# A change to a kernel

A Trainium2 kernel in raw Bass. Each change is traced through the code before it is run; then its result is given, and at the end why.

## The inputs

The reference program's inputs, by name, type and shape:

~~~text
x: float32 [4, 256, 160]
ctx_2048: float32 [4, 1601, 256]
fside_S_0: float32 [256]
L0_xattn_W_q: float32 [160, 160]
L0_xattn_W_k: float32 [256, 160]
L0_xattn_W_v: float32 [256, 160]
L0_xattn_W_k_ip: float32 [256, 160]
L0_xattn_W_v_ip: float32 [256, 160]
L0_xattn_W_out: float32 [160, 160]
L0_xattn_b_out: float32 [160]
~~~

## The kernel

This version passes the check below. Parts that the changes do not touch are left out, as marked.

~~~python
from contextlib import ExitStack
import concourse.bass as bass
from concourse import mybir
ALU = mybir.AluOpType
ACT = mybir.ActivationFunctionType
F16 = mybir.dt.float16
F32 = mybir.dt.float32
AX = mybir.AxisListType
P = 128
LN2 = 0.6931471805599453
EPS = 1e-12
SEM_SCALE = 0.5
X_SCALE = 64.0
K_SCALE = 32.0
HEADS = 20
IP = 4
DH = 8
def xattn(nc, x, xT, ctx, ctxT, smask, Wq, Wk, Wv, Wkip, Wvip, Wout, bout, ip_tokens, ident, bdk_mask, bdv_mask, out):
    B, S, C = x.shape
    T = ctx.shape[1] - IP
    E = ctx.shape[2]
    NE = E // P
    NH = S // P
    BH = B * HEADS
    MG = 2
    CG = C // MG
    HG = HEADS // MG
    SOFT = DH ** -0.5
    Q_SCALE = 32.0 * SOFT
    S_SCALE = 2.0 ** -10
    P_SHIFT = 14 * LN2
    NT = (T + P - 1) // P
    TAIL = T - (NT - 1) * P
    G0 = (NT - 1) // 2 * P + TAIL
    GM = (T + 1) // 2
    MC = 400
    G1_FIRST = T - GM
    UNITS = (NT + 3) // 4
    KROWS = 3 * DH
    KR = KROWS + 2
    assert (NT - 1) % 4 == 0 and 2 * MC - 1 == GM and G0 >= GM and T - G0 == (NT - 1) // 2 * P
    def slot_token(slot):
        if slot == NT - 1:
            return (NT - 1) // 2 * P, TAIL
        u, k = divmod(slot, 4)
        return (2 * u + k, 0)[0] * P if k < 2 else G0 + (2 * u + k - 2) * P, P
    def slot_column(slot):
        t0, n = slot_token(slot)
        return (0, t0, n) if slot == NT - 1 or slot % 4 < 2 else (1, t0 - G1_FIRST, n)
    CG_IP = E
    CG_ONE = E + IP
    CG_V = CG_ONE + 2
    W_AUG = CG_V + DH
    W_RES = W_AUG - E
    k_dram = nc.dram_tensor("k_stacked", (3, BH * DH, T), F16).ap()
    q_dram = nc.dram_tensor("q_stacked", (3, BH * DH, S), F16).ap()
    with ExitStack() as st:
        def sb(name, shape, dt):
            return st.enter_context(nc.sbuf_tensor(name, shape, dt))
        def psum(name, shape, dt):
            return st.enter_context(nc.psum_tensor(name, shape, dt))
        def sem(name):
            return st.enter_context(nc.semaphore(name))
        ctx_parts = sb("ctx_parts", [P, B, 2, NT, CG_V], F16)
        v_parts = sb("v_parts", [P, 2, NT, B * C], F16)
# ... lines 66 to 71 left out
        x_sb = sb("x_sb", [P, B * NH, C], F32)
        ip_scores = sb("ip_scores", [P, B, HEADS, NH, IP], F32)
        ip_values = sb("ip_values", [HEADS * IP, B * C], F32)
        heads_out = sb("heads_out", [P, BH, NH, W_RES], F32)
        sem_sq = sb("sem_sq", [P, BH, NH], F32)
        half_pow = sb("half_pow", [P, HEADS * NH], F32)
        k_sb = sb("k_sb", [P, 2, G0 + G0 % 2], F16)
        q_sb = sb("q_sb", [P, 2, S], F16)
        q_max = sb("q_max", [P, S], F16)
        max_cols = sb("max_cols", [P, NH, P], F16)
        aug = sb("aug", [P, 2, 2, NT, W_AUG], F16)
        p_hi = sb("p_hi", [P, 2, NT, S], F16)
        p_lo = sb("p_lo", [P, 2, NT, S], F16)
        p_32 = sb("p_32", [P, NT, S], F32)
# ... lines 86 to 106 left out
        w_in = sem("w_in")
        x_in = sem("x_in")
        ip_in = sem("ip_in")
        wkv_in = [sem("wk_in"), sem("wv_in")]
        c_in = [[sem(f"c_in{b}_{h}") for h in range(2)] for b in range(B)]
        cT_in = [[sem(f"cT_in{b}_{c}") for c in range(2)] for b in range(B)]
        init = sem("init")
        pro_pe = sem("pro_pe")
        pro_act = sem("pro_act")
        pro_dve = sem("pro_dve")
        pro_pool = sem("pro_pool")
        pool_init = sem("pool_init")
        dve_init = sem("dve_init")
# ... lines 120 to 125 left out
        kq_in = [sem(f"kq_in{i}") for i in range(2)]
# ... lines 127 to 132 left out
        exps = sem("exps")
        lo_dve = sem("lo_dve")
        lo_pool = sem("lo_pool")
# ... lines 136 to 143 left out
        def view(tensor, start, shape, dt):
            flat = tensor[0:shape[0]]
            size = shape[1] * shape[2] * (2 if dt == F32 else 1)
            flat = flat.rearrange("p a b c -> p (a b c)") if len(flat.shape) == 4 else flat.rearrange("p a b c d -> p (a b c d)")
            part = flat[:, start:start + size]
            part = part.bitcast(F32) if dt == F32 else part
            return part.rearrange("p (a b) -> p a b", a=shape[1])
        TALL = T + IP
        W_SCALE = 64.0
        PART = NE * TALL
# ... lines 154 to 181 left out
        N_WIN = 6
        V_PER = 3
        V_USES = (NT + V_PER - 1) // V_PER
        K_USES = 2 * MG
        ORDER = """in_cols 0 0, in_cols 0 1, in_ip, in_x, w 0, cols 0 0, cols 0 1, in_cols 1 0, in_cols 1 1, in_rows 0 0,
            k 0 0, w 1, copies, k 0 1, k 0 2, in_consts, norms, ipk, k 0 3, in_rows 0 1, ipv 0, ipv 1, cols 1 0, unit 0, blocks, out_k 0 0, out_k 0 1,
            q 0, v 0 0, in_cols 2 0, cols 1 1, v 0 1, scale 0 1, rows 0 0, q 1, out_q 0,
            v 0 2, in_rows 1 0, v 0 3, unit 1, v 0 4, rows 0 1, out_q 1, in_cols 2 1, in_residual, in_head 0,
            k 1 0, ips 0, v 1 0, in_rows 1 1, k 1 1, cols 2 0, ips 1, rows 1 0, scale 1 1, v 1 1, in_head 1, k 1 2, v 1 2, cols 2 1, rows 1 1, m 0 0,
            out_k 1 0, in_cols 3 0, k 1 3, v 1 3, out_k 1 1, v 1 4, unit 2, in_rows 2 0, in_cols 3 1,
            k 2 0, v 2 0, k 2 1, cols 3 0, rows 2 0, scale 2 1, m 0 1, v 2 1, in_rows 2 1, k 2 2, v 2 2, m 0 2, out_k 2 0,
            cols 3 1, rows 2 1, k 2 3, v 2 3, m 0 3, in_rows 3 0, out_k 2 1, v 2 4, unit 3, in_rows 3 1, in_aug 0,
            k 3 0, turn 0, v 3 0, k 3 1, m 1 0, rows 3 0, scale 3 1, v 3 1, k 3 2, m 1 1, rows 3 1, v 3 2, out_k 3 0,
            k 3 3, m 1 2, out_k 3 1, in_aug 1, v 3 3, s 0, m 1 3, s 1, v 3 4, s 2, s 3, turn 1"""
        ORDER = [tuple(int(w) if w.isdigit() else w for w in step.split()) for step in ORDER.split(",")]
        def tally(order):
            return {name: i + 1 for i, name in enumerate(order)}
        def share(*kinds):
            return tally([step for step in ORDER if step[0] in kinds])
        PE_AT = share("k", "v", "norms", "ipk", "ipv", "q", "ips")
        ACT_AT = share("w", "cols", "rows", "k", "v", "q", "ips")
        DVE_AT = share("w", "cols", "scale", "k", "v", "unit", "norms", "ipk", "ipv", "blocks", "q")
        POOL_AT = share("rows")
        V_LAST = V_USES - 1
        def v_use(i):
            s0 = V_PER * i
            k = min(V_PER, NT - s0)
            rows = P if s0 + k < NT else TAIL
            assert rows == P or k == 1
            return s0, k, rows, val_ps[i % 2][0:rows, 0:k * (C + IP)].rearrange("p (s c) -> p s c", s=k)
        AUG_SLOTS = (slice(0, 6), slice(6, NT))
        ROWS_OF = (slice(0, 6), slice(6, NT))
        POST_AT = tally(["den", "eps", "guard", "rden", "dots", "fused", "fmax", "shifted", "fsum", "rsum", "masked",
                         "probs", "text", "probsT", "oT", "y"])
        POST_DVE = len(POST_AT)
        POST_OWN = POST_AT["text"]
        POST_END = POST_DVE * B + POST_OWN
        LATE = 2
        def unit_slots(u):
            return (4 * u, min(4, NT - 4 * u), P if u < UNITS - 1 else TAIL)
        def lo_unit(engine, u, par):
            s0, k, rows = unit_slots(u)
            return engine.tensor_tensor(p_lo[0:rows, par, s0:s0 + k, :], p_32[0:rows, s0:s0 + k, :],
                                        p_hi[0:rows, par, s0:s0 + k, :], ALU.subtract)
        def rows_pieces(b, h):
            full = slice(ROWS_OF[h].start, min(ROWS_OF[h].stop, NT - 1))
            return [(slice(0, P), full)] + ([(slice(0, TAIL), slice(NT - 1, NT))] if h == 1 else [])
        def post_base(k):
            return POST_DVE * (B - 1) + POST_OWN if isinstance(k, int) and k == B else k * POST_DVE
        @block.sync
        def _(sp):
            def head_load(n, par):
                for g in range(2):
                    cols = slice(0, G0) if g == 0 else slice(G1_FIRST, T)
                    w = G0 if g == 0 else GM
                    sp.dma_start(k_sb[64 * g:64 * g + KROWS, par, 0:w],
                                 k_dram[:, bass.ds(n * DH, DH), cols]).then_inc(kq_in[par], 16)
                    sp.dma_start(q_sb[64 * g:64 * g + KROWS, par, :],
                                 q_dram[:, bass.ds(n * DH, DH), :]).then_inc(kq_in[par], 16)
            def aug_load(b, par):
                for i, slots in enumerate(AUG_SLOTS):
                    for part in range(2):
                        sp.dma_start(aug[:, par, part, slots, 0:CG_V],
                                     ctx_parts[:, bass.ds(b, 1), part, slots, :].rearrange("p o s c -> p (o s) c")
                                     ).then_inc(aug_in[par][i], 16)
            def rows_load(b, h):
                if b:
                    sp.wait_ge(pro_pool, POOL_AT["rows", b - 1, h])
                elif h == 0:
                    sp.wait_ge(pro_act, ACT_AT["w", 0])
                for s in range(NT)[ROWS_OF[h]][::2]:
                    t0, n = slot_token(s)
                    if n == P:
                        sp.dma_start(c_rows[:, s:s + 2, :], ctx[b, t0:t0 + 2 * P, :].rearrange("(s p) c -> p s c", p=P)
                                     ).then_inc(c_in[b][h], 16)
                    else:
                        sp.dma_start(c_rows[0:n, s, :], ctx[b, t0:t0 + n, :]).then_inc(c_in[b][h], 16)
            def columns_load(b, c):
                if b:
                    sp.wait_ge(pro_dve, DVE_AT["cols", b - 1, c])
                cols = slice(c * 2 * MC, 2 * MC if c == 0 else TALL)
                sp.dma_start(cT_raw[:, :, cols], ctxT[b].rearrange("(e p) t -> p e t", p=P)[:, :, cols]
                             ).then_inc(cT_in[b][c], 16)
            def keys_store(b, mg):
                sp.wait_ge(pro_dve, DVE_AT["k", b, 2 + mg])
                row = b * C + mg * CG
                for r, part in enumerate([kh, kl, kh]):
                    sp.dma_start(k_dram[r, row:row + CG, :], part[:, mg, 0:T]).then_inc(k_out[mg], 16)
            def queries_store(mg):
                sp.wait_ge(pro_dve, DVE_AT["q", mg])
                for r, part in enumerate([qh, qh, ql]):
                    sp.dma_start(q_dram[r].rearrange("(b g c) s -> c g b s", b=B, g=MG)[:, mg, :, :],
                                 part[:, mg, :].rearrange("c (b s) -> c b s", b=B)).then_inc(q_out, 16)
            def residual_load():
                sp.wait_ge(q_out, 16 * 3 * MG)
                sp.dma_start(x_sb[:], x.rearrange("b (h p) c -> p (b h) c", p=P)).then_inc(x_in, 16)
            def first_head_load(n):
                if n == 0:
                    for mg in range(MG):
                        sp.wait_ge(k_out[mg], 16 * 3)
                    sp.wait_ge(q_out, 16 * 3 * MG)
                    sp.wait_ge(pool_init, 2)
                head_load(n, n)
            def first_aug_load(par):
                if par == 0:
                    sp.wait_ge(pro_dve, DVE_AT["cols", B - 1, 1])
                else:
                    for mg in range(MG):
                        sp.wait_ge(k_out[mg], 16 * 3 * B)
                aug_load(0, par)
            def ip_weights_load():
                sp.dma_start(wkip_sb, Wkip.rearrange("(e p) n -> p e n", p=P)).then_inc(ip_in, 16)
                sp.dma_start(wvip_sb, Wvip.rearrange("(e p) n -> p e n", p=P)).then_inc(ip_in, 16)
            def queries_load():
                sp.dma_start(xT_sb, xT.rearrange("(g c) t -> c g t", g=MG)).then_inc(q_in, 16)
                sp.dma_start(wq_sb, Wq.rearrange("(g c) n -> c g n", g=MG)).then_inc(q_in, 16)
            def constants_load():
                sp.dma_start(bdk_mask_sb[:], bdk_mask).then_inc(w_in, 16)
                sp.dma_start(bdv_mask_sb[:], bdv_mask).then_inc(w_in, 16)
                sp.dma_start(ident32[:], ident).then_inc(w_in, 16)
                sp.dma_start(wout_sb[:], Wout.rearrange("(g c) n -> c g n", g=MG)).then_inc(w_in, 16)
                sp.dma_start(bout_sb[:], bout.rearrange("(o c) -> o c", o=1)).then_inc(w_in, 16)
                sp.dma_start(smask_sb[:], smask).then_inc(w_in, 16)
            parts = {"in_ip": ip_weights_load, "in_x": queries_load, "in_consts": constants_load, "in_rows": rows_load, "in_cols": columns_load, "out_k": keys_store, "out_q": queries_store,
                     "in_residual": residual_load, "in_head": first_head_load, "in_aug": first_aug_load}
            for name in ORDER:
                if name[0] in parts:
                    parts[name[0]](*name[1:])
            sp.wait_ge(scores, UNITS)
            head_load(2, 0)
            def step(n, par):
                sp.wait_ge(scores, UNITS * (n + 2))
                head_load(n + 3, 1 - par)
            with sp.Fori(0, B - 1) as b:
                with sp.Fori(0, HEADS // 2 - 1) as j:
# ... lines 317 to 332 left out
        def _(pool):
            nc.gpsimd.memset(ctx_parts[:, :, :, NT - 1, 0:CG_ONE], 0.0)
            nc.gpsimd.memset(v_parts[:, :, NT - 1, :], 0.0)
            nc.gpsimd.memset(q_sb[:], 0.0)
            nc.gpsimd.memset(max_cols[:], 0.0)
            nc.gpsimd.memset(half_pow[:], -0.5)
            nc.gpsimd.memset(ctx_parts[:, :, 0, :, CG_ONE:CG_ONE + 1], X_SCALE)
            nc.gpsimd.memset(ctx_parts[:, :, 0, :, CG_ONE + 1:CG_V], 0.0)
            nc.gpsimd.memset(ctx_parts[:, :, 1, :, CG_ONE:CG_V], 0.0).then_inc(pool_init, 1)
            pool.wait_ge(pro_dve, DVE_AT["norms",])
            pool.wait_ge(pool_init, 1)
            nc.gpsimd.tensor_tensor(ip_rn[:], ip_n2[:], half_pow[:, 0:B * IP], ALU.pow).then_inc(pool_ip, 1)
            pool.wait_ge(pool_ip, 1)
            nc.gpsimd.tensor_tensor(ip_unit[:], ip_cols[:], ip_rn[:].unsqueeze(1).to_broadcast([P, NE, B * IP]),
                                    ALU.mult).then_inc(pool_ip, 1)
            def rows_lo(b, h):
                pool.wait_ge(pro_act, ACT_AT["rows", b, h])
                for p_, slots in rows_pieces(b, h):
                    last = nc.gpsimd.tensor_tensor(ctx_parts[p_, b, 1, slots, 0:E], c_rows[p_, slots, :],
                                                   ctx_parts[p_, b, 0, slots, 0:E], ALU.subtract)
                return last
            for name in ORDER:
                if name == ("k", 1, 0):
                    pool.wait_ge(pro_pe, PE_AT["q", 1])
                    nc.gpsimd.memset(k_sb[:], -K_SCALE * 32.0).then_inc(pool_init, 1)
                if name[0] == "rows":
                    rows_lo(*name[1:]).then_inc(pro_pool, 1)
            def values_of(m, par):
                nc.gpsimd.tensor_copy(aug[:, par, :, :, CG_V:W_AUG],
                                      v_parts[:, :, :, bass.ds(m * DH, DH)]).then_inc(v_cols, 1)
            def lo_parts(m, par):
                for u in (1, 3):
                    pool.wait_ge(exps, UNITS * m + (u + 1))
                    lo_unit(nc.gpsimd, u, par).then_inc(lo_pool, 1)
            def head(m, par, between=lambda: None):
                pool.wait_ge(val_done[1], m - 1)
                values_of(m, par)
                between()
                lo_parts(m, par)
            def post_pow(k, heads):
                g0, g1 = heads.start * NH, heads.stop * NH
                pool.wait_ge(post_dve, post_base(k) + POST_AT["guard"])
                nc.gpsimd.tensor_tensor(rnorm[:].rearrange("p h n -> p (h n)")[:, g0:g1],
                                        guard[:].rearrange("p h n -> p (h n)")[:, g0:g1],
                                        half_pow[:, g0:g1], ALU.pow).then_inc(post_pool, 1)
            def post_values(b):
                nc.gpsimd.tensor_copy(ip_values_b[:], ip_values[:, bass.ds(b * C, C)]).then_inc(post_ipv, 1)
            pool.wait_ge(pro_dve, DVE_AT["cols", B - 1, 1])
            values_of(0, 0)
            pool.wait_ge(pro_pe, PE_AT["v", B - 1, V_LAST])
            lo_parts(0, 0)
            for mg in range(MG):
                pool.wait_ge(k_out[mg], 16 * 3 * B)
            values_of(1, 1)
            lo_parts(1, 1)
            with pool.Fori(0, B - 1) as b:
                with pool.Fori(0, HEADS // 2 - 1) as j:
                    m = b * HEADS + j * 2 + 2
                    head(m, 0)
                    head(m + 1, 1)
                m = b * HEADS + HEADS
                head(m, 0)
# ... lines 395 to 405 left out
        def _(act):
            act.dma_start(wk_raw, Wk.rearrange("(e p) n -> p e n", p=P)).then_inc(wkv_in[0], 16)
            act.dma_start(wv_raw, Wv.rearrange("(e p) n -> p e n", p=P)).then_inc(wkv_in[1], 16)
            act.dma_start(ip_cols[:], ip_tokens.rearrange("(e p) t -> p e t", p=P)).then_inc(ip_in, 16)
            def weights_hi(i):
                act.wait_ge(wkv_in[i], 16)
                if i == 0:
                    return nc.scalar.activation(wk_sb[:, 0], wk_raw, ACT.Copy, scale=W_SCALE)
                for par in range(2):
                    last = nc.scalar.activation(wv_sb[:, par, 0, :, 0:C], wv_raw, ACT.Copy, scale=W_SCALE)
                return last
            def columns_hi(b, c):
                act.wait_ge(cT_in[b][c], 16)
                if b >= 2:
                    act.wait_ge(pro_pe, PE_AT["v", b - 2, V_LAST])
                cols = slice(c * 2 * MC, 2 * MC if c == 0 else TALL)
                return nc.scalar.activation(cT[b % 2][0][:, :, cols], cT_raw[:, :, cols], ACT.Copy, scale=X_SCALE)
# ... lines 423 to 437 left out
            def key_hi(b, i):
                c, mg = divmod(i, MG)
                act.wait_ge(pro_pe, PE_AT["k", b, i])
                if b >= 1 and c == 0:
                    act.wait_ge(k_out[mg], 16 * 3 * b)
                return nc.scalar.activation(kh[:, mg, 2 * MC * c:2 * MC * (c + 1)].rearrange("p (a t) -> p a t", a=2),
                                            sc_ps[mg][0:CG, :, 0:MC], ACT.Copy, scale=K_SCALE / (X_SCALE * W_SCALE))
            def value_hi(b, i):
                s0, k, rows, src = v_use(i)
                act.wait_ge(pro_pe, PE_AT["v", b, i])
                if (b, i) == (0, 0):
                    act.wait_ge(pro_dve, DVE_AT["w", 1])
                nc.scalar.activation(v_parts[0:rows, 0, s0:s0 + k, b * C:(b + 1) * C], src[:, :, 0:C], ACT.Copy,
                                     scale=1.0 / W_SCALE)
                return nc.scalar.activation(ctx_parts[0:rows, b, 0, s0:s0 + k, CG_IP:CG_ONE], src[:, :, C:C + IP],
                                            ACT.Copy, scale=1.0 / W_SCALE)
            def queries_hi(mg):
                act.wait_ge(pro_pe, PE_AT["q", mg])
                src = sc_ps[mg][0:CG, :, :].rearrange("c a t -> c (a t)")
                nc.scalar.activation(qT_sb[:, mg, :], src, ACT.Copy)
                return nc.scalar.activation(qh[:, mg, :], src, ACT.Copy, scale=Q_SCALE)
            def ip_scores_out(i):
                act.wait_ge(pro_pe, PE_AT["ips", i])
                for b in (2 * i, 2 * i + 1):
                    c0 = (b % 2) * NH * HEADS * IP
                    last = nc.scalar.activation(
                        ip_scores[:, b, :, :, :], max_ps[:, i, c0:c0 + NH * HEADS * IP].rearrange(
                            "p (a h i) -> p h a i", a=NH, h=HEADS), ACT.Copy, scale=SOFT)
                return last
            def exp_unit(m, u, par, first=False):
                act.wait_ge(scores, UNITS * m + (u + 1))
                if not first:
                    if u % 2 == 0:
                        act.wait_ge(lo_dve, 2 * m - 2 + (u // 2 + 1))
                    else:
                        act.wait_ge(lo_pool, 2 * m - 2 + (u // 2 + 1))
                s0, k, rows = unit_slots(u)
                src = sc_ps[u % 2][0:rows, :, :].rearrange("p a t -> p (a t)")[:, 0:k * S]
                nc.scalar.activation(p_32[0:rows, s0:s0 + k, :].rearrange("p s q -> p (s q)"), src, ACT.Exp,
                                     bias=P_SHIFT, scale=S_SCALE)
                nc.scalar.activation(p_hi[0:rows, par, s0:s0 + k, :].rearrange("p s q -> p (s q)"), src, ACT.Exp,
                                     bias=P_SHIFT, scale=S_SCALE).then_inc(exps, 1)
            def read_values(n, half):
                act.wait_ge(val_done[half], n + 1)
                nc.scalar.activation(val_ps[half][:, 0:E], val_ps[half][:, 0:E], ACT.Square,
                                     accum_out=sem_sq[:, bass.ds(n, 1), half])
                nc.scalar.activation(heads_out[:, bass.ds(n, 1), half, :].rearrange("p o c -> p (o c)"),
                                     val_ps[half][:, E:W_AUG], ACT.Copy).then_inc(val_read[half], 1)
            def post_exp(k, heads=range(HEADS)):
                act.wait_ge(post_dve, post_base(k) + POST_AT["shifted"])
                part = fused[:, heads.start:heads.stop].rearrange("p h n i -> p (h n i)")
                nc.scalar.activation(part, part, ACT.Exp).then_inc(post_act, 1)
            def store(b):
                act.wait_ge(post_dve, post_base(b + 1) if not isinstance(b, int) else POST_END)
                act.dma_start(out[bass.ds(b, 1), :, :].rearrange("o (h p) c -> p (o h) c", p=P),
                              x_sb[:, bass.ds(b * NH, NH), :]).then_inc(y_out, 16)
            def step(n, par, has_next=True, post_b=None):
                if has_next:
                    act.wait_ge(val_done[1], n)
                    exp_unit(n + 1, 0, 1 - par)
                if post_b is not None:
                    post_exp(*post_b)
                if has_next:
                    exp_unit(n + 1, 1, 1 - par)
                    exp_unit(n + 1, 2, 1 - par)
                read_values(n, 0)
                if has_next:
                    exp_unit(n + 1, 3, 1 - par)
                read_values(n, 1)
# ... lines 507 to 537 left out
        def _(dve):
            def weights_lo(i):
                dve.wait_ge(pro_act, ACT_AT["w", i])
                targets = [(wk_sb[:, 1], wk_raw, wk_sb[:, 0])] if i == 0 else [
                    (wv_sb[:, par, 1, :, 0:C], wv_raw, wv_sb[:, par, 0, :, 0:C]) for par in range(2)]
                for out_, raw, hi in targets:
                    last = nc.vector.scalar_tensor_tensor(out=out_, in0=raw, scalar=W_SCALE, in1=hi, op0=ALU.mult,
                                                          op1=ALU.subtract)
                return last
            def rows_scale(b, h):
                dve.wait_ge(c_in[b][h], 16 * len(range(NT)[ROWS_OF[h]][::2]))
                for p_, slots in rows_pieces(b, h):
                    last = nc.vector.tensor_scalar(c_rows[p_, slots, :], c_rows[p_, slots, :], X_SCALE, None, ALU.mult)
                return last
            def columns_lo(b, c):
                dve.wait_ge(pro_act, ACT_AT["cols", b, c])
                cols = slice(c * 2 * MC, 2 * MC if c == 0 else TALL)
                return nc.vector.scalar_tensor_tensor(out=cT[b % 2][1][:, :, cols], in0=cT_raw[:, :, cols],
                                                      scalar=X_SCALE, in1=cT[b % 2][0][:, :, cols], op0=ALU.mult,
                                                      op1=ALU.subtract)
            def key_lo(b, i):
                c, mg = divmod(i, MG)
                dve.wait_ge(pro_act, ACT_AT["k", b, i])
                cols = slice(2 * MC * c, 2 * MC * (c + 1))
                return nc.vector.scalar_tensor_tensor(
                    out=kl[:, mg, cols].rearrange("p (a t) -> p a t", a=2), in0=sc_ps[mg][0:CG, :, 0:MC],
                    scalar=K_SCALE / (X_SCALE * W_SCALE), in1=kh[:, mg, cols].rearrange("p (a t) -> p a t", a=2),
                    op0=ALU.mult, op1=ALU.subtract)
            def value_lo(b, i):
                s0, k, rows, src = v_use(i)
                dve.wait_ge(pro_act, ACT_AT["v", b, i])
                nc.vector.scalar_tensor_tensor(
                    out=v_parts[0:rows, 1, s0:s0 + k, b * C:(b + 1) * C], in0=src[:, :, 0:C], scalar=1.0 / W_SCALE,
                    in1=v_parts[0:rows, 0, s0:s0 + k, b * C:(b + 1) * C], op0=ALU.mult, op1=ALU.subtract)
                return nc.vector.scalar_tensor_tensor(
                    out=ctx_parts[0:rows, b, 1, s0:s0 + k, CG_IP:CG_ONE], in0=src[:, :, C:C + IP],
                    scalar=1.0 / W_SCALE, in1=ctx_parts[0:rows, b, 0, s0:s0 + k, CG_IP:CG_ONE], op0=ALU.mult,
                    op1=ALU.subtract)
# ... lines 576 to 586 left out
            def norms():
                dve.wait_ge(pro_pe, PE_AT["norms",])
                return nc.vector.tensor_scalar(ip_n2[:], max_ps[:, 0, 0:B * IP], EPS * EPS, None, ALU.max)
            def ip_keys():
                dve.wait_ge(pro_pe, PE_AT["ipk",])
                return nc.vector.tensor_copy(kipT[:], max_ps[0:CG, 1, 0:MG * B * IP].rearrange("p (g i) -> p g i", g=MG))
            def ip_values_out(i):
                dve.wait_ge(pro_pe, PE_AT["ipv", i])
                for b in (2 * i, 2 * i + 1):
                    last = nc.vector.tensor_tensor(ip_values[:, b * C:(b + 1) * C],
                                                   val_ps[i][0:HEADS * IP, (b % 2) * C:(b % 2 + 1) * C],
                                                   bdv_mask_sb[:], ALU.mult)
                return last
            def blocks():
                dve.wait_ge(pro_dve, DVE_AT["ipk",])
                for g in range(MG):
                    last = nc.vector.tensor_tensor(
                        bdk[:, g], kipT[:, g, :].rearrange("p (b i) -> p b i", b=B).unsqueeze(2).to_broadcast(
                            [CG, B, HG, IP]),
                        bdk_mask_sb[:].unsqueeze(1).unsqueeze(3).to_broadcast([CG, B, HG, IP]), ALU.mult)
                return last
            def queries_lo(mg):
                dve.wait_ge(pro_act, ACT_AT["q", mg])
                return nc.vector.scalar_tensor_tensor(
                    out=ql[:, mg, :], in0=sc_ps[mg][0:CG, :, :].rearrange("c a t -> c (a t)"), scalar=Q_SCALE,
                    in1=qh[:, mg, :], op0=ALU.mult, op1=ALU.subtract)
            def chunk_max(m, c):
                dve.wait_ge(max_scores, 4 * m + (c + 1))
                nc.vector.tensor_reduce(mx[:, c // 2, c % 2:c % 2 + 1], max_ps[:, :, 0:MC], AX.XY,
                                        ALU.max).then_inc(max_free, 1)
            part_cols = max_cols[:].rearrange("p n (g c) -> p n g c", g=2)
            def max_parts_out(m):
                dve.wait_ge(max_free, 5 * m + 4)
                nc.vector.tensor_tensor(mx1[:], mx[:, :, 0], mx[:, :, 1], ALU.max).then_inc(max_one, 1)
                dve.wait_ge(max_one, m + 1)
                nc.vector.tensor_scalar(part_cols[:, :, :, KROWS], mx1[:].unsqueeze(2).to_broadcast([P, NH, 2]),
                                        S_SCALE, None, ALU.mult).then_inc(max_parts, 1)
                dve.wait_ge(max_parts, 2 * m + 1)
                nc.vector.scalar_tensor_tensor(out=part_cols[:, :, :, KROWS + 1],
                                               in0=mx1[:].unsqueeze(2).to_broadcast([P, NH, 2]), scalar=S_SCALE,
                                               in1=part_cols[:, :, :, KROWS], op0=ALU.mult,
                                               op1=ALU.subtract).then_inc(max_parts, 1)
            def max_to_rows(m, par, first=False):
                dve.wait_ge(max_rows, m + 1)
                if not first:
                    dve.wait_ge(scores, UNITS * m)
                nc.vector.tensor_tensor(q_max[:], q_sb[:, par, :], max_ps[:, 0, 0:S], ALU.add).then_inc(max_free, 1)
            def lo_parts(m, u, par):
                dve.wait_ge(exps, UNITS * m + (u + 1))
                lo_unit(nc.vector, u, par).then_inc(lo_dve, 1)
            def post_step(k, name, instruction):
                instruction.then_inc(post_dve, 1)
                dve.wait_ge(post_dve, post_base(k) + POST_AT[name])
            def post_norms(k, b, heads=range(HEADS)):
                h0, h = heads.start, len(heads)
                def flat(t):
                    return t[:, h0:h0 + h].rearrange("p h n -> p (h n)")
# ... lines 644 to 658 left out
                def over_ip(t):
                    return t[:, h0:h0 + h].rearrange("p h n -> p (h n)").unsqueeze(2).to_broadcast([P, h * NH, IP])
# ... lines 661 to 691 left out
            def post_copy(k, b, count, name, out_, in_):
                dve.wait_ge(post_pe, 3 * b + count)
                post_step(k, name, nc.vector.tensor_copy(out_, in_))
            def post_probsT(k, b):
                post_copy(k, b, 1, "probsT", probsT[:].rearrange("p n s -> p (n s)"), post_ps[0:HEADS * IP, 0:S])
            def post_oT(k, b):
                post_copy(k, b, 2, "oT", oT[0:CG].rearrange("p g s -> p (g s)"), post_ps[0:CG, 0:MG * S])
            def post_y(k, b):
                x_rows = x_sb[:, bass.ds(b * NH, NH), :].rearrange("p n c -> p (n c)")
                dve.wait_ge(post_pe, 3 * b + 3)
                post_step(k, "y", nc.vector.tensor_tensor(x_rows, post_ps[:, 0:NH * C], x_rows, ALU.add))
            def step(n, par, maxima=True, post=None):
                post = post or {}
                def place(name):
                    post.get(name, lambda: None)()
                if maxima:
                    chunk_max(n + 2, 0)
                place("first")
                lo_parts(n + 1, 0, 1 - par)
                if maxima:
                    chunk_max(n + 2, 1)
                    chunk_max(n + 2, 2)
                place("middle")
                lo_parts(n + 1, 2, 1 - par)
                if maxima:
                    chunk_max(n + 2, 3)
                    max_parts_out(n + 2)
                    place("turn")
                    max_to_rows(n + 2, par)
                place("last")
            nc.vector.memset(ones_sb[:], 1.0).then_inc(dve_init, 1)
            parts = {"w": weights_lo, "cols": columns_lo, "scale": rows_scale, "k": key_lo, "v": value_lo,
                     "unit": unit_columns, "norms": norms, "ipk": ip_keys, "ipv": ip_values_out, "blocks": blocks,
                     "q": queries_lo}
            for name in ORDER:
# ... lines 727 to 736 left out
                if name[0] in parts:
                    parts[name[0]](*name[1:]).then_inc(pro_dve, 1)
                if name[0] == "m":
                    chunk_max(*name[1:])
                if name[0] == "turn":
                    dve.wait_ge(pool_init, 2)
                    max_parts_out(name[1])
                    max_to_rows(name[1], name[1], first=(name[1] == 0))
            lo_parts(0, 0, 0)
            lo_parts(0, 2, 0)
            dve.wait_ge(x_in, 16)
            step(0, 0)
            step(1, 1)
            with dve.Fori(0, B - 1) as b:
                with dve.Fori(0, HEADS // 2 - 1) as j:
                    n = b * HEADS + j * 2 + 2
                    step(n, 0)
# ... lines 754 to 772 left out
        def _(pe):
# ... lines 774 to 804 left out
            def norms():
                pe.wait_ge(dve_init, 2)
                for e in range(NE):
                    last = nc.tensor.matmul(max_ps[:, 0, 0:B * IP], ones_sb[:], ip_sq[:, e, :], start=(e == 0),
                                            stop=(e == NE - 1))
                return last
            def ip_keys():
                for mg in range(MG):
                    for e in range(NE):
                        last = nc.tensor.matmul(max_ps[0:CG, 1, mg * B * IP:(mg + 1) * B * IP],
                                                wkip_sb[:, e, mg * CG:(mg + 1) * CG], ip_cols[:, e, :],
                                                start=(e == 0), stop=(e == NE - 1))
                return last
            def ip_values_of(i):
                for b in (2 * i, 2 * i + 1):
                    for e in range(NE):
                        last = nc.tensor.matmul(val_ps[i][0:HEADS * IP, (b % 2) * C:(b % 2 + 1) * C], ip_rep[:, e, b, :],
                                                wvip_sb[:, e, :], start=(e == 0), stop=(e == NE - 1))
                return last
            def queries(mg):
                pe.wait_ge(q_in, 32)
                pe.wait_ge(pro_dve, DVE_AT["k", 0, 2 + mg])
                for a in range(2):
                    for g in range(MG):
                        last = nc.tensor.matmul(sc_ps[mg][0:CG, a, :], wq_sb[:, g, mg * CG:(mg + 1) * CG],
                                                xT_sb[:, g, a * 512:(a + 1) * 512], start=(g == 0), stop=(g == MG - 1))
                return last
            def ip_scores_of(i):
                pe.wait_ge(pro_act, ACT_AT["q", 1])
                pe.wait_ge(pro_dve, DVE_AT["blocks",])
                for b in (2 * i, 2 * i + 1):
# ... lines 836 to 840 left out
                                                    bdk[:, mg, b, :, :].rearrange("p h i -> p (h i)"), start=True,
                                                    stop=True)
                return last
            def max_chunk(m, g, c, par):
                half, chunk = divmod(c, 2)
                if c == 0:
                    pe.wait_ge(kq_in[par], 64 * (g + 1))
                if not isinstance(m, int) or m > 0 or c > 0:
                    pe.wait_ge(max_free, 5 * m + c)
                col = chunk * (MC - 1)
                for r in range(2):
                    last = nc.tensor.matmul(max_ps[:, r, 0:MC], q_sb[64 * r:64 * r + KR, par, half * P:(half + 1) * P],
                                            k_sb[64 * r:64 * r + KR, par, col:col + MC], start=True, stop=True)
                last.then_inc(max_scores, 1)
            def max_turn(m):
                pe.wait_ge(max_parts, 2 * m + 2)
                for half in range(NH):
                    last = nc.tensor.matmul(max_ps[:, 0, half * P:(half + 1) * P], max_cols[:, half, :], ident16[:],
                                            start=True, stop=True)
                last.then_inc(max_rows, 1)
            def score_unit(m, u, par, first=False):
                if u == 0:
                    pe.wait_ge(max_free, 5 * m + 5)
                if not first or u >= 2:
                    pe.wait_ge(exps, UNITS * m + (u - 1))
                s0, k, rows = unit_slots(u)
                for s in ([s0, s0 + 2, s0 + 1, s0 + 3] if k == 4 else [s0]):
                    r, col, n = slot_column(s)
                    at = s - s0
                    last = nc.tensor.matmul(sc_ps[u % 2][0:n, at // 2, (at % 2) * S:(at % 2 + 1) * S],
                                            k_sb[64 * r:64 * r + KR, par, col:col + n], q_max[64 * r:64 * r + KR, :],
                                            start=True, stop=True)
                last.then_inc(scores, 1)
            def value_slot(n, half, s, par):
                rows = slot_token(s)[1]
                if half == 0 and s % 4 == 0:
                    u = s // 4
                    if u % 2 == 0:
                        pe.wait_ge(lo_dve, 2 * n + (u // 2 + 1))
                    else:
                        pe.wait_ge(lo_pool, 2 * n + (u // 2 + 1))
                if half == 0 and s == 0:
                    pe.wait_ge(v_cols, n + 1)
                if s == 0:
                    pe.wait_ge(val_read[half], n)
                hi = p_hi[0:rows, par, s, half * P:(half + 1) * P]
                lo = p_lo[0:rows, par, s, half * P:(half + 1) * P]
                x_hi = aug[0:rows, par, 0, s, 0:W_AUG]
                x_lo = aug[0:rows, par, 1, s, 0:W_AUG]
                acc = val_ps[half][:, 0:W_AUG]
                nc.tensor.matmul(acc, hi, x_hi, start=(s == 0), stop=False)
                nc.tensor.matmul(acc, hi, x_lo, start=False, stop=False)
                last = nc.tensor.matmul(acc, lo, x_hi, start=False, stop=(s == NT - 1))
                if s == NT - 1:
                    last.then_inc(val_done[half], 1)
            def post_turn_probs(b, k=None):
                pe.wait_ge(post_dve, post_base(b if k is None else k) + POST_AT["text"])
                for half in range(NH):
                    last = nc.tensor.transpose(post_ps[0:HEADS * IP, half * P:(half + 1) * P],
                                               probs[:, half, :, :].rearrange("p h i -> p (h i)"), ident32[:])
                last.then_inc(post_pe, 1)
            def post_turn_out(b, k=None):
                pe.wait_ge(post_dve, post_base(b if k is None else k) + POST_AT["probsT"])
                pe.wait_ge(post_ipv, b + 1)
                for g in range(MG):
                    for half in range(NH):
                        dst = post_ps[0:CG, (g * NH + half) * P:(g * NH + half + 1) * P]
                        nc.tensor.matmul(dst, text[:, half, g * CG:(g + 1) * CG], ident32[:], start=True, stop=False)
                        last = nc.tensor.matmul(dst, ip_values_b[:, g * CG:(g + 1) * CG], probsT[:, half, :],
                                                start=False, stop=True)
                last.then_inc(post_pe, 1)
            def post_project(b, k=None):
                pe.wait_ge(post_dve, post_base(b if k is None else k) + POST_AT["oT"])
                for half in range(NH):
                    dst = post_ps[:, half * C:(half + 1) * C]
                    for g in range(MG):
                        nc.tensor.matmul(dst, oT[0:CG, g, half * P:(half + 1) * P], wout_sb[:, g, :], start=(g == 0),
                                         stop=False)
                    last = nc.tensor.matmul(dst, ones_sb[0:1, :], bout_sb[:], start=False, stop=True)
                last.then_inc(post_pe, 1)
            def step(g, par, score=True, maxima=True, post=None, aug_b=None):
                n = g * 2 + par
                post = post or {}
                between = {}
                if score:
                    for place, u in ((0, 0), (1, 1), (6, 2), (11, 3)):
                        between[place] = lambda u=u: score_unit(n + 1, u, 1 - par)
                if maxima:
                    for place, c in ((2, 0), (7, 1), (12, 2), (17, 3)):
                        between[place] = lambda c=c: max_chunk(n + 2, g + 1, c, par)
                    between[22] = lambda: max_turn(n + 2)
                for half in range(NH):
                    for s in range(NT):
                        for i, slots in enumerate(AUG_SLOTS):
                            if aug_b is not None and half == 0 and s == slots.start:
                                pe.wait_ge(aug_in[par][i], 32 * (aug_b + 1))
                        value_slot(n, half, s, par)
                        place = half * NT + s
                        between.get(place, lambda: None)()
                        post.get(place, lambda: None)()
# ... lines 941 to 976 left out
def kernel(x, ctx_2048, fside_S_0, L0_xattn_W_q, L0_xattn_W_k, L0_xattn_W_v, L0_xattn_W_k_ip, L0_xattn_W_v_ip,
# ... lines 978 to 983 left out
    B, S, C = x.shape
# ... lines 985 to 1006 left out
    args = [nc.dram_tensor(k, v.shape, mb.dt.from_np(v.dtype), kind="ExternalInput").ap() for k, v in arrays.items()]
    out = nc.dram_tensor("out_y", (B, S, C), mb.dt.float32, kind="ExternalOutput").ap()
# ... lines 1009 to 1012 left out
~~~

## The check

Each version is built for the chip and then run in the instruction-level simulator with its race detector on. The run must end, and the outputs must be finite and agree with the reference within bounds. A version can fail by a data race, a semaphore race, a deadlock, NaN or inf, wrong values, a read of memory that it has not written, or a refusal by the build. The simulator fills memory that was never written with NaN and refuses most reads of bytes that still belong to an earlier tile. The race detector takes semaphore waits and drains, with what follows from them, as order. Queue order serves between TensorE's matmuls and transposes, except in the row-tile case below; on another engine it does not order a compute instruction's write after an earlier compute instruction's read, whatever the distance. It also counts as data races, when nothing orders them, two engines on one PSUM bank and 32-partition quadrant, reads included; two matmuls from different row tiles of one tiling mode into one bank and quadrant; and two Pool instructions in which different Q7 cores both read or both write the same 16 partitions, the cores being counted from each operand's start partition. A wait on an engine's compute instruction covers its earlier compute instructions. Most reads of SBUF or PSUM bytes last written under another tensor's name are refused, padding included.

## Change 1, to the kernel above

~~~diff
--- before.py
+++ after.py
@@ -39,6 +39,9 @@
     KROWS = 3 * DH
     KR = KROWS + 2
     assert (NT - 1) % 4 == 0 and 2 * MC - 1 == GM and G0 >= GM and T - G0 == (NT - 1) // 2 * P
+    STACK = 64 + TAIL
+    TAIL_COL = (NT - 1) // 2 * P
+    DUP = STACK - TAIL
     def slot_token(slot):
         if slot == NT - 1:
             return (NT - 1) // 2 * P, TAIL
@@ -46,7 +49,9 @@
         return (2 * u + k, 0)[0] * P if k < 2 else G0 + (2 * u + k - 2) * P, P
     def slot_column(slot):
         t0, n = slot_token(slot)
-        return (0, t0, n) if slot == NT - 1 or slot % 4 < 2 else (1, t0 - G1_FIRST, n)
+        if slot == NT - 1:
+            return 0, TAIL_COL, STACK
+        return (0, t0, n) if slot % 4 < 2 else (1, t0 - G1_FIRST, n)
     CG_IP = E
     CG_ONE = E + IP
     CG_V = CG_ONE + 2
@@ -75,7 +80,7 @@
         heads_out = sb("heads_out", [P, BH, NH, W_RES], F32)
         sem_sq = sb("sem_sq", [P, BH, NH], F32)
         half_pow = sb("half_pow", [P, HEADS * NH], F32)
-        k_sb = sb("k_sb", [P, 2, G0 + G0 % 2], F16)
+        k_sb = sb("k_sb", [P, 2, (G0 + DUP) // 2 * 2 + 2], F16)
         q_sb = sb("q_sb", [P, 2, S], F16)
         q_max = sb("q_max", [P, S], F16)
         max_cols = sb("max_cols", [P, NH, P], F16)
@@ -110,7 +115,8 @@
         wkv_in = [sem("wk_in"), sem("wv_in")]
         c_in = [[sem(f"c_in{b}_{h}") for h in range(2)] for b in range(B)]
         cT_in = [[sem(f"cT_in{b}_{c}") for c in range(2)] for b in range(B)]
-        init = sem("init")
+        ones_set = sem("ones_set")
+        twice = [sem(f"twice{b}") for b in range(B)]
         pro_pe = sem("pro_pe")
         pro_act = sem("pro_act")
         pro_dve = sem("pro_dve")
@@ -190,9 +196,9 @@
             k 1 0, ips 0, v 1 0, in_rows 1 1, k 1 1, cols 2 0, ips 1, rows 1 0, scale 1 1, v 1 1, in_head 1, k 1 2, v 1 2, cols 2 1, rows 1 1, m 0 0,
             out_k 1 0, in_cols 3 0, k 1 3, v 1 3, out_k 1 1, v 1 4, unit 2, in_rows 2 0, in_cols 3 1,
             k 2 0, v 2 0, k 2 1, cols 3 0, rows 2 0, scale 2 1, m 0 1, v 2 1, in_rows 2 1, k 2 2, v 2 2, m 0 2, out_k 2 0,
-            cols 3 1, rows 2 1, k 2 3, v 2 3, m 0 3, in_rows 3 0, out_k 2 1, v 2 4, unit 3, in_rows 3 1, in_aug 0,
+            cols 3 1, rows 2 1, k 2 3, v 2 3, m 0 3, in_rows 3 0, out_k 2 1, v 2 4, unit 3, in_rows 3 1, twice 0, twice 1, twice 2, in_aug 0,
             k 3 0, turn 0, v 3 0, k 3 1, m 1 0, rows 3 0, scale 3 1, v 3 1, k 3 2, m 1 1, rows 3 1, v 3 2, out_k 3 0,
-            k 3 3, m 1 2, out_k 3 1, in_aug 1, v 3 3, s 0, m 1 3, s 1, v 3 4, s 2, s 3, turn 1"""
+            k 3 3, m 1 2, out_k 3 1, in_aug 1, twice 3, v 3 3, s 0, m 1 3, s 1, v 3 4, s 2, s 3, turn 1"""
         ORDER = [tuple(int(w) if w.isdigit() else w for w in step.split()) for step in ORDER.split(",")]
         def tally(order):
             return {name: i + 1 for i, name in enumerate(order)}
@@ -218,9 +224,15 @@
         POST_END = POST_DVE * B + POST_OWN
         LATE = 2
         def unit_slots(u):
-            return (4 * u, min(4, NT - 4 * u), P if u < UNITS - 1 else TAIL)
+            return (4 * u, min(4, NT - 4 * u), P if u < UNITS - 1 else STACK)
+        POOL_UNIT = 1
+        def lo_count(m, u):
+            return (UNITS - 1) * m + (u + 1 if u < POOL_UNIT else u)
         def lo_unit(engine, u, par):
             s0, k, rows = unit_slots(u)
+            if u == UNITS - 1:
+                return engine.tensor_tensor(p_hi[64:STACK, par, s0, :], p_32[64:STACK, s0, :],
+                                            p_hi[64:STACK, par, s0, :], ALU.subtract)
             return engine.tensor_tensor(p_lo[0:rows, par, s0:s0 + k, :], p_32[0:rows, s0:s0 + k, :],
                                         p_hi[0:rows, par, s0:s0 + k, :], ALU.subtract)
         def rows_pieces(b, h):
@@ -236,6 +248,9 @@
                     w = G0 if g == 0 else GM
                     sp.dma_start(k_sb[64 * g:64 * g + KROWS, par, 0:w],
                                  k_dram[:, bass.ds(n * DH, DH), cols]).then_inc(kq_in[par], 16)
+                    if g == 0:
+                        sp.dma_start(k_sb[0:KROWS, par, G0:G0 + DUP],
+                                     k_dram[:, bass.ds(n * DH, DH), G0 - DUP:G0]).then_inc(kq_in[par], 16)
                     sp.dma_start(q_sb[64 * g:64 * g + KROWS, par, :],
                                  q_dram[:, bass.ds(n * DH, DH), :]).then_inc(kq_in[par], 16)
             def aug_load(b, par):
@@ -284,6 +299,7 @@
                 head_load(n, n)
             def first_aug_load(par):
                 if par == 0:
+                    sp.wait_ge(twice[0], 32)
                     sp.wait_ge(pro_dve, DVE_AT["cols", B - 1, 1])
                 else:
                     for mg in range(MG):
@@ -302,11 +318,19 @@
                 sp.dma_start(wout_sb[:], Wout.rearrange("(g c) n -> c g n", g=MG)).then_inc(w_in, 16)
                 sp.dma_start(bout_sb[:], bout.rearrange("(o c) -> o c", o=1)).then_inc(w_in, 16)
                 sp.dma_start(smask_sb[:], smask).then_inc(w_in, 16)
-            parts = {"in_ip": ip_weights_load, "in_x": queries_load, "in_consts": constants_load, "in_rows": rows_load, "in_cols": columns_load, "out_k": keys_store, "out_q": queries_store,
+            def short_slot_twice(b):
+                sp.wait_ge(pro_act, max(ACT_AT["rows", b, 1], ACT_AT["v", b, V_LAST]))
+                sp.dma_start(ctx_parts[64:STACK, b, 0, NT - 1, 0:CG_ONE],
+                             ctx_parts[0:TAIL, b, 0, NT - 1, 0:CG_ONE]).then_inc(twice[b], 16)
+                sp.dma_start(v_parts[64:STACK, 0, NT - 1, b * C:(b + 1) * C],
+                             v_parts[0:TAIL, 0, NT - 1, b * C:(b + 1) * C]).then_inc(twice[b], 16)
+            parts = {"twice": short_slot_twice, "in_ip": ip_weights_load, "in_x": queries_load, "in_consts": constants_load, "in_rows": rows_load, "in_cols": columns_load, "out_k": keys_store, "out_q": queries_store,
                      "in_residual": residual_load, "in_head": first_head_load, "in_aug": first_aug_load}
             for name in ORDER:
                 if name[0] in parts:
                     parts[name[0]](*name[1:])
+            for b in range(B):
+                sp.wait_ge(twice[b], 32)
             sp.wait_ge(scores, UNITS)
             head_load(2, 0)
             def step(n, par):
@@ -338,7 +362,11 @@
             nc.gpsimd.memset(half_pow[:], -0.5)
             nc.gpsimd.memset(ctx_parts[:, :, 0, :, CG_ONE:CG_ONE + 1], X_SCALE)
             nc.gpsimd.memset(ctx_parts[:, :, 0, :, CG_ONE + 1:CG_V], 0.0)
-            nc.gpsimd.memset(ctx_parts[:, :, 1, :, CG_ONE:CG_V], 0.0).then_inc(pool_init, 1)
+            nc.gpsimd.memset(ctx_parts[:, :, 1, :, CG_ONE:CG_V], 0.0).then_inc(ones_set, 1)
+            pool.wait_ge(ones_set, 1)
+            nc.gpsimd.memset(ctx_parts[32:64, :, 0, NT - 1, CG_ONE:CG_ONE + 1], 0.0).then_inc(ones_set, 1)
+            pool.wait_ge(ones_set, 2)
+            nc.gpsimd.memset(ctx_parts[32:TAIL, :, 0, NT - 1, CG_ONE:CG_ONE + 1], X_SCALE).then_inc(pool_init, 1)
             pool.wait_ge(pro_dve, DVE_AT["norms",])
             pool.wait_ge(pool_init, 1)
             nc.gpsimd.tensor_tensor(ip_rn[:], ip_n2[:], half_pow[:, 0:B * IP], ALU.pow).then_inc(pool_ip, 1)
@@ -361,9 +389,8 @@
                 nc.gpsimd.tensor_copy(aug[:, par, :, :, CG_V:W_AUG],
                                       v_parts[:, :, :, bass.ds(m * DH, DH)]).then_inc(v_cols, 1)
             def lo_parts(m, par):
-                for u in (1, 3):
-                    pool.wait_ge(exps, UNITS * m + (u + 1))
-                    lo_unit(nc.gpsimd, u, par).then_inc(lo_pool, 1)
+                pool.wait_ge(exps, UNITS * m + (POOL_UNIT + 1))
+                lo_unit(nc.gpsimd, POOL_UNIT, par).then_inc(lo_pool, 1)
             def head(m, par, between=lambda: None):
                 pool.wait_ge(val_done[1], m - 1)
                 values_of(m, par)
@@ -378,6 +405,7 @@
             def post_values(b):
                 nc.gpsimd.tensor_copy(ip_values_b[:], ip_values[:, bass.ds(b * C, C)]).then_inc(post_ipv, 1)
             pool.wait_ge(pro_dve, DVE_AT["cols", B - 1, 1])
+            pool.wait_ge(twice[0], 32)
             values_of(0, 0)
             pool.wait_ge(pro_pe, PE_AT["v", B - 1, V_LAST])
             lo_parts(0, 0)
@@ -385,6 +413,8 @@
                 pool.wait_ge(k_out[mg], 16 * 3 * B)
             values_of(1, 1)
             lo_parts(1, 1)
+            for b in range(1, B):
+                pool.wait_ge(twice[b], 32)
             with pool.Fori(0, B - 1) as b:
                 with pool.Fori(0, HEADS // 2 - 1) as j:
                     m = b * HEADS + j * 2 + 2
@@ -467,10 +497,10 @@
             def exp_unit(m, u, par, first=False):
                 act.wait_ge(scores, UNITS * m + (u + 1))
                 if not first:
-                    if u % 2 == 0:
-                        act.wait_ge(lo_dve, 2 * m - 2 + (u // 2 + 1))
+                    if u == POOL_UNIT:
+                        act.wait_ge(lo_pool, m)
                     else:
-                        act.wait_ge(lo_pool, 2 * m - 2 + (u // 2 + 1))
+                        act.wait_ge(lo_dve, lo_count(m - 1, u))
                 s0, k, rows = unit_slots(u)
                 src = sc_ps[u % 2][0:rows, :, :].rearrange("p a t -> p (a t)")[:, 0:k * S]
                 nc.scalar.activation(p_32[0:rows, s0:s0 + k, :].rearrange("p s q -> p (s q)"), src, ACT.Exp,
@@ -716,6 +746,8 @@
                 if maxima:
                     chunk_max(n + 2, 3)
                     max_parts_out(n + 2)
+                lo_parts(n + 1, 3, 1 - par)
+                if maxima:
                     place("turn")
                     max_to_rows(n + 2, par)
                 place("last")
@@ -744,6 +776,7 @@
                     max_to_rows(name[1], name[1], first=(name[1] == 0))
             lo_parts(0, 0, 0)
             lo_parts(0, 2, 0)
+            lo_parts(0, 3, 0)
             dve.wait_ge(x_in, 16)
             step(0, 0)
             step(1, 1)
@@ -844,7 +877,7 @@
             def max_chunk(m, g, c, par):
                 half, chunk = divmod(c, 2)
                 if c == 0:
-                    pe.wait_ge(kq_in[par], 64 * (g + 1))
+                    pe.wait_ge(kq_in[par], 80 * (g + 1))
                 if not isinstance(m, int) or m > 0 or c > 0:
                     pe.wait_ge(max_free, 5 * m + c)
                 col = chunk * (MC - 1)
@@ -872,26 +905,26 @@
                                             start=True, stop=True)
                 last.then_inc(scores, 1)
             def value_slot(n, half, s, par):
-                rows = slot_token(s)[1]
+                rows, lower = (P, P) if s < NT - 1 else (STACK, TAIL)
                 if half == 0 and s % 4 == 0:
                     u = s // 4
-                    if u % 2 == 0:
-                        pe.wait_ge(lo_dve, 2 * n + (u // 2 + 1))
+                    if u == POOL_UNIT:
+                        pe.wait_ge(lo_pool, n + 1)
                     else:
-                        pe.wait_ge(lo_pool, 2 * n + (u // 2 + 1))
+                        pe.wait_ge(lo_dve, lo_count(n, u))
                 if half == 0 and s == 0:
                     pe.wait_ge(v_cols, n + 1)
                 if s == 0:
                     pe.wait_ge(val_read[half], n)
                 hi = p_hi[0:rows, par, s, half * P:(half + 1) * P]
-                lo = p_lo[0:rows, par, s, half * P:(half + 1) * P]
                 x_hi = aug[0:rows, par, 0, s, 0:W_AUG]
-                x_lo = aug[0:rows, par, 1, s, 0:W_AUG]
+                x_lo = aug[0:lower, par, 1, s, 0:W_AUG]
                 acc = val_ps[half][:, 0:W_AUG]
                 nc.tensor.matmul(acc, hi, x_hi, start=(s == 0), stop=False)
-                nc.tensor.matmul(acc, hi, x_lo, start=False, stop=False)
-                last = nc.tensor.matmul(acc, lo, x_hi, start=False, stop=(s == NT - 1))
-                if s == NT - 1:
+                last = nc.tensor.matmul(acc, hi[0:lower], x_lo, start=False, stop=(s == NT - 1))
+                if s < NT - 1:
+                    nc.tensor.matmul(acc, p_lo[:, par, s, half * P:(half + 1) * P], x_hi, start=False, stop=False)
+                else:
                     last.then_inc(val_done[half], 1)
             def post_turn_probs(b, k=None):
                 pe.wait_ge(post_dve, post_base(b if k is None else k) + POST_AT["text"])
~~~

### Trace

1. Hunks in order.
- Constants `STACK`, `TAIL_COL`, `DUP`; the tail slot scores `STACK` columns; `k_sb` grows.
- `ones_set` and `twice[b]` replace `init`; `ORDER` gains `twice` steps.
- `unit_slots`, `lo_count`, `lo_unit`: the tail's low part goes into `p_hi[64:STACK]`.
- `head_load`: a fifth DMA on `kq_in`; `first_aug_load` waits on `twice[0]`.
- `short_slot_twice`: two SBUF-to-SBUF DMAs in `ctx_parts` and `v_parts`; later SP waits.
- Pool: two new memsets in the ones column, unit 1 only, `twice` waits.
- ACT, DVE and PE: new `lo_dve`/`lo_pool` counts, `kq_in` 80, two matmuls for the tail slot.

2. Numbers. `GM` = 799, so T is 1597 or 1598. `NT` = 13, `UNITS` = 4. The assert needs T − G0 = 768, which holds for both, so `TAIL` is 61 or 62. The printed line `T = ctx.shape[1] - IP` makes T 1601 − 4 = 1597, so `TAIL` is 61. With 61: `STACK` = 125, `DUP` = 64, `G0` = 829, `TAIL_COL` = 768, and the `k_sb` width is 893//2·2+2 = 894. The growth is about 256 bytes per partition.

3. Tail scores. The new DMA writes `k_sb[0:24, par, 829:893]` from tokens 765..828. The score matmul reads columns 768..892. Rows 0..60 are tokens 768..828, rows 61..63 are tokens 765..767, and rows 64..124 are tokens 768..828 again. Partitions 24, 25 of the new columns come from `memset(k_sb[:], ...)`, which `sp.wait_ge(pool_init, 2)` puts before the first load. The destination is disjoint from `0:G0`. Five DMAs of 16 give 80 per load, matching `80 * (g + 1)`. The reload sits behind `sp.wait_ge(scores, UNITS * (n + 2))`, which covers the wider read.

4. Arithmetic of the tail. `hi` holds high parts on rows 0..60 and low parts on rows 64..124. `x_hi` rows 64..124 repeat rows 0..60, so the first matmul gives hi·x_hi + lo·x_hi, and the second, on 61 rows, adds hi·x_lo. Rows 61..63 need zero `x_hi`. Columns `0:CG_ONE` and `v_parts` slot 12 are memset to 0, the ones column is zeroed on 32..63 and restored on `32:TAIL`, and column `CG_ONE + 1` is 0. The copy omits the ones column, but rows 64.. keep `X_SCALE` from the full memset. The probabilities on rows 61..63 belong to real tokens under the same maximum, so they are finite and the values agree.

5. Counts. `lo_count(m, u)` = 3m+1, 3m+2, 3m+3 for u = 0, 2, 3. DVE issues units 0, 2, 3 per head, both in the prologue (`lo_parts(0, 3, 0)`) and in `step`, where the new call is outside `if maxima`. ACT at m = 1 waits for 1, 2, 3 and `lo_pool` ≥ 1. PE at n = 0 waits for the same; at n = 79 it waits for 238, 239, 240 and `lo_pool` ≥ 80. Each semaphore has one incrementing engine.

6. Cycle through the moved unit 3? In PE `step(n)`, place 11 issues `score_unit(n+1, 3)`, place 17 `max_chunk(.., 3)` and place 22 `max_turn`. DVE runs `chunk_max(n+2, 3)`, `max_parts_out`, then `lo_parts(n+1, 3)`, which needs `exps` ≥ 4(n+1)+4. ACT issues `exp_unit(n+1, 3)` after `read_values(n, 0)`, which needs `val_done[0]` from place 12. PE slot 12 of head n needs `lo_dve` ≥ 3n+3 from the previous DVE step. Nothing there waits on `max_to_rows(n+2)`, which DVE runs after it, so no cycle forms.

7. In-place write of `p_hi[64:STACK]`. DVE writes after `exps`. ACT overwrites that parity at head m+2, behind `act.wait_ge(val_done[1], n)` and `lo_dve` ≥ `lo_count(m+1, 3)`. All three operands start at partition 64, so both SBUF inputs share a quadrant.

8. The `twice` DMAs on SP. `twice 0..2` wait on ACT steps of batches up to 2, which precede them in `ORDER`. `twice 3` stands after `in_aug 1` and waits for ACT `v 3 4`, which follows `s 0`, `s 1`. SP has already issued both head loads, both aug loads and all key stores. ACT `v 3 4` needs PE `v 3 4`; the score steps before it need `turn 0` and `exps`, none of which need SP's later `head_load(2, 0)`. The source's high parts are written by ACT and covered by the `pro_act` wait; the body of `rows_hi` is left out.

9. The copy's destination against the Pool memsets. `memset(ctx_parts[:, :, :, NT - 1, 0:CG_ONE], 0.0)` wrote rows 64..124 first. SP earlier passed `sp.wait_ge(pool_init, 2)` at `in_head 0`, which covers Pool's earlier instructions. Readers come next: `aug_load(0, ·)` follows `twice[0]` ≥ 32, and later batches follow the SP loop over `twice[b]`. Pool's `values_of(0, 0)` and `values_of(1, 1)` read batch-0 columns after `twice[0]`, while `twice[1..3]` write columns b·C onward, which are disjoint. The loop heads follow the remaining waits.

10. New Pool memsets and their neighbours. The first follows `pool.wait_ge(ones_set, 1)`, which covers all earlier memsets. The second follows `ones_set` ≥ 2. Their operands start at partition 32, so by the detector's counting cores 0, 1 serve partitions 32..63, where full-range instructions use cores 2, 3. The Trainium skill, GPSIMD Engine Reference, warns that consecutive Pool instructions are no barrier between cores. The next Pool instruction sits behind `pool.wait_ge(pool_init, 1)`, whose increment moved to the last memset, so the pair is ordered. `pool_init` still reaches 1 and then 2 from Pool alone. Ranges of 32 and 29 partitions from 32 stay inside one quadrant.

11. Row tiles in `val_ps`. Slot 12 now issues a matmul with 125 rows, then one with 61 rows from partition 0, into one bank. The Trainium skill, PSUM, forbids simultaneous writes from different row tiles of one tiling mode into one bank and quadrant. The 125-row one uses the full array and the 61-row one sits at row position 0; no second 64-row tile at partition 64 writes `val_ps`. The tail score matmul (row tile 0) writes `sc_ps[1]` bank 0, partitions 0..124, after `exps` ≥ 4m+2, when unit 1 was read; that bank holds only row-tile-0 slots.

12. Removed items. `init` has no use among the printed lines; `ones_set` takes its place. Pool's dropped wait on `exps` for unit 3 guarded only that low part. Pool's write of `p_lo` unit 1 is still behind `val_done[1]` ≥ m−1. `lo_unit` and `value_slot` neither write nor read `p_lo` slot 12 now. `unit_columns` and `values` are left out.

13. Weighing. Counts agree, no cycle was found, and the stacked product equals the former three terms. The riskiest new accesses are the partition-32 Pool memsets, closed by `pool.wait_ge(ones_set, 1)`, `ones_set` ≥ 2 and `pool.wait_ge(pool_init, 1)`, and the `twice` copies, closed by the `pro_act` and `twice[b]` waits. A race in those copies through lines left out is the remaining risk. The forecast is a pass.

Verdict before the run: it passes the check (chance of passing: 77 in 100).

### Result

The version passed the check.

## Why change 1 passed

A near version failed with a data race:

~~~text
RaceCondition: Serialization hazard (Pool instruction with Q7 core 4 reading SBUF partitions 64-79 then Pool instruction with Q7 core 0 reading SBUF partitions 64-79): the earlier instruction is Pool instruction #32 and engine Pool is only synchronized with Pool instructions through #30 when the current instruction issues; two Q7 cores both reading, or both writing, the same 16 SBUF partitions at the same time can corrupt data and hang the Pool engine (seen on trn2 hardware). Make the Pool engine wait for the earlier instruction's completion before it issues the current one.
Earlier instruction:
[cut]
~~~

From that version to this one (the hunks that bear on the fault; 2 others are left out):

~~~diff
--- before.py
+++ after.py
@@ -226,4 +226,7 @@
         def unit_slots(u):
             return (4 * u, min(4, NT - 4 * u), P if u < UNITS - 1 else STACK)
+        POOL_UNIT = 1
+        def lo_count(m, u):
+            return (UNITS - 1) * m + (u + 1 if u < POOL_UNIT else u)
         def lo_unit(engine, u, par):
             s0, k, rows = unit_slots(u)
@@ -387,7 +390,6 @@
                                       v_parts[:, :, :, bass.ds(m * DH, DH)]).then_inc(v_cols, 1)
             def lo_parts(m, par):
-                for u in (1, 3):
-                    pool.wait_ge(exps, UNITS * m + (u + 1))
-                    lo_unit(nc.gpsimd, u, par).then_inc(lo_pool, 1)
+                pool.wait_ge(exps, UNITS * m + (POOL_UNIT + 1))
+                lo_unit(nc.gpsimd, POOL_UNIT, par).then_inc(lo_pool, 1)
             def head(m, par, between=lambda: None):
                 pool.wait_ge(val_done[1], m - 1)
@@ -745,4 +747,6 @@
                     chunk_max(n + 2, 3)
                     max_parts_out(n + 2)
+                lo_parts(n + 1, 3, 1 - par)
+                if maxima:
                     place("turn")
                     max_to_rows(n + 2, par)
@@ -773,4 +777,5 @@
             lo_parts(0, 0, 0)
             lo_parts(0, 2, 0)
+            lo_parts(0, 3, 0)
             dve.wait_ge(x_in, 16)
             step(0, 0)
~~~

The fragile place is the tail's new low part, `engine.tensor_tensor(p_hi[64:STACK, par, s0, :], p_32[64:STACK, s0, :], ...)`, whose operands start at partition 64. The rule comes from the message and the check: two Q7 cores must not both read, or both write, the same 16 partitions unordered, with cores counted from the operand's start partition. The Trainium skill, GPSIMD Engine Reference, states that consecutive Pool instructions do not act as a barrier between cores.

The near version kept `for u in (1, 3):` on Pool. Unit 1 starts at partition 0, so core 4 reads partitions 64-79. Unit 3 starts at 64, so core 0 reads them. Between the two stood only `pool.wait_ge(exps, ...)`, a semaphore ACT increments, and the message reports Pool synchronized through #30 only. The current instruction is unit 3, the only printed Pool instruction that starts at partition 64; instruction #32, whose text is cut from the message, fits unit 1 just before it. The same loop was safe in the original kernel because unit 3 covered `0:TAIL`, with the same core on each partition.

This version leaves Pool `lo_unit(nc.gpsimd, POOL_UNIT, par)` alone and gives unit 3 to VectorE through `lo_parts(n + 1, 3, 1 - par)` and `lo_parts(0, 3, 0)`. The printed Pool instructions that still start off partition 0 are the two memsets from partition 32, fenced by `ones_set` ≥ 1, `ones_set` ≥ 2 and `pool_init` ≥ 1. Behaviour on the chip: not run.

The trace in hindsight. One clause of step 8 is false: `s 0` and `s 1`, the score steps before `v 3 4`, need no `exps`, since `UNITS * m + (u - 1)` is at most 0 for m = 0 and u < 2; its conclusion stands. Steps 5 and 10 decided it: step 5 matched the `lo_dve` and `lo_pool` counts, and step 10 applied the Q7 core rule to the partition-32 memsets. Step 7 noted the start at partition 64 but tested it only against VectorE's quadrant rule. It never saw that the move off Pool is what keeps that instruction safe, so step 13 left it out of the ranking. Steps 5 and 6 took the left-out loop tails to follow `step`, and steps 8 and 12 rested on `rows_hi`, `unit_columns` and `values`. The pass settles, for the simulator, the doubt about the `twice` copies and the 61-row matmul into `val_ps`.

To carry over. When a change gives a Pool compute operand a new start partition, count the cores from that start and compare with the neighbouring Pool instructions. Where another core likewise reads, or likewise writes, the same 16 partitions, look for a wait on the earlier instruction's completion or an explicit drain, or confirm the instruction now runs on another engine.
